# A change to a kernel

A Trainium2 kernel in raw Bass. Each change is traced through the code before it is run; then its result is given, and at the end why.

## The inputs

From the reference program:

~~~python
kernel_name = 'mk_adj_preln_d4_adj_r2_645b92'
~~~

The reference program's inputs, by name, type and shape:

~~~text
x: float32 [64, 128, 128]
adj: float32 [64, 128, 128]
L0_gnn_pool_p: float32 [128]
L0_gnn_W_ih: float32 [384, 128]
L0_gnn_W_hh: float32 [384, 128]
L0_gnn_b_ih: float32 [384]
L0_gnn_b_hh: float32 [384]
L0_gnn_W0: float32 [1, 128, 128]
L1_gnn_W_ioux: float32 [256, 128]
L1_gnn_b_ioux: float32 [256]
L1_gnn_W_iouh: float32 [256, 128]
L1_gnn_b_iouh: float32 [256]
L1_gnn_W_coux: float32 [128, 128]
L1_gnn_b_coux: float32 [128]
L1_gnn_W_couh: float32 [128, 128]
L1_gnn_b_couh: float32 [128]
L2_gnn_eps: float32 [1]
L2_gnn_W1: float32 [128, 256]
L2_gnn_b1: float32 [256]
L2_gnn_W2: float32 [256, 128]
L2_gnn_b2: float32 [128]
L3_gnn_W_rel: float32 [128, 128]
L3_gnn_b_rel: float32 [128]
L3_gnn_W_root: float32 [128, 128]
L3_gnn_ln_gamma: float32 [128]
L3_gnn_ln_beta: float32 [128]
~~~

## The kernel

This version passes the check below. Parts that the changes do not touch are left out, as marked.

~~~python
from contextlib import ExitStack
import concourse.bass as bass
from concourse import mybir
F32 = mybir.dt.float32
BF16 = mybir.dt.bfloat16
ALU = mybir.AluOpType
ACT = mybir.ActivationFunctionType
AX_X = mybir.AxisListType.X
P = 128
UN = 4
BLK = 8
GB = P // BLK
PRO = 24
RING = 2 * UN
SB = 4
LAG = 3
BAND = BLK + LAG - 1
LN_EPS = 1e-5
SMALLEST = 2.0 ** -126
def need(eng, sem, count):
    if isinstance(count, int) and count <= 0:
        return
# ... lines 23 to 43 stand in the diff
    if isinstance(t, int):
        return tile[:, t, :]
    return tile[:, bass.ds(t, 1), :].rearrange("p a d -> p (a d)")
def rows(tensor, t):
    if isinstance(t, int):
        return tensor[t, :, :]
    return tensor[bass.ds(t, 1), :, :].rearrange("a n m -> n (a m)")
def graph_layers(nc, d, out):
    x, adj = d["x"], d["adj"]
    T, N, D = x.shape
    NBLK = N // BLK
    NG = T // GB
# ... lines 56 to 60 left out
    with ExitStack() as ctx:
        def sb(name, shape):
            return ctx.enter_context(nc.sbuf_tensor(name, shape, F32))
        def sem(name):
            return ctx.enter_context(nc.semaphore(name))
        banks = [ctx.enter_context(nc.psum_tensor(f"bank{i}", [P, 512], F32)) for i in range(8)]
        ident = sb("ident", [P, P])
        below = sb("below", [P, P])
# ... lines 69 to 71 left out
        early = sb("early", [P, 13 * P + UN * 2 * P])
        w_nat = early[:, 0:13 * P].rearrange("p (i k) -> p i k", k=P)
        w_t = sb("w_t", [P, 13, P])
# ... lines 75 to 91 left out
        far_cols = NG * NG * NG * SB * BLK
        bdiag = sb("bdiag", [P, (SB + 1) * SB // 2 * T * BLK + 3 * far_cols])
        RUN = [(SB - e) * BLK for e in range(SB)]
        bd_near, o = [], 0
        for run in RUN:
            bd_near.append(bdiag[:, o:o + T * run].rearrange("p (g b i) -> p g b i", g=NG, b=GB))
            o += T * run
        bd_far = bdiag[:, o:o + 3 * far_cols].rearrange("p (c g b i) -> p c g b i", c=3, g=GB, b=SB)
# ... lines 100 to 106 left out
        st_a = sb("st_a", [P, UN, 6])
        mv_a = sb("mv_a", [P, UN, 2])
        rs_a = sb("rs_a", [P, UN, 3])
# ... lines 110 to 113 left out
        xa_s = early[:, 13 * P:13 * P + UN * 2 * P].rearrange("p (u n) -> p u n", u=UN)
# ... lines 115 to 120 left out
        zw_s = sb("zw_s", [P, P])
        omz_s = sb("omz_s", [P, P])
        m_s = sb("m_s", [P, P])
        wn_s = sb("wn_s", [P, 2, P])
        st_b = sb("st_b", [P, UN, 6])
        mv_b = sb("mv_b", [P, UN, 2])
        rs_b = sb("rs_b", [P, UN, 3])
        h_b = sb("h_b", [P, UN, D])
        s_const = sem("const_ready")
        s_wload, s_wload3 = sem("weights_loaded"), sem("stage3_weights_loaded")
        s_xload = [sem("x_head_loaded"), sem("x_rest_loaded")]
        s_wt_ps = sem("w_turned")
# ... lines 133 to 139 stand in the diff
        at_ps, at_sb = sem("at_turned"), sem("at_copied")
        stA, mvA, rsA0, rsA = sem("stats_a"), sem("mean_var_a"), sem("var_eps_a"), sem("rstd_a")
        nmA, hA = sem("mean_rstd_a"), sem("h_a_ready")
        sc_done, th_done = sem("score_ready"), sem("tanh_score_ready")
        dv = sem("row_sum_steps")
        sb_ps = sem("score_dinv_spread")
        rk, pick_done = sem("rank_steps"), sem("pick_ready")
        adjn_done = sem("adjn_ready")
        xa_ps, xa_sb = sem("xa_product"), sem("xa_copied")
        r_ps, z_ps, n_ps = sem("r_gate_sum"), sem("z_gate_sum"), sem("n_gate_sum")
        r_done, z_done, n_done = sem("r_ready"), sem("z_ready"), sem("n_ready")
        hn_done, pre_done, zo_done, m_done, w_ready, omz_done = (sem("hn_scaled"), sem("n_input_ready"), sem("zw_ready"),
                                                       sem("omz_n_ready"), sem("w_ready"), sem("omz_ready"))
        wt_ps, wn_sb = sem("w_new_turned"), sem("w_new_copied")
        out_ps, x1_done = sem("layer0_product"), sem("x1_ready")
        mask_done = sem("adjn_masked")
        cleared = sem("block_diagonals_cleared")
        stB, mvB, rsB0, rsB = sem("stats_b"), sem("mean_var_b"), sem("var_eps_b"), sem("rstd_b")
        nmB, hB = sem("mean_rstd_b"), sem("h_b_ready")
        ht_ps, ht_sb = sem("h_b_turned"), sem("h_t_ready")
        bR, bZ, bN, bAT, bSB, bXA, bW, bO = banks
# ... lines 161 to 168 stand in the diff
        rx = sb("rx", [P, T])
        terms = sb("terms", [P, 5, T])
        omz, zx, c_omz, c_zx, xp_a = (terms[:, i, :] for i in range(5))
        fresh = sb("fresh", [P, 2, T])
        t1, p1 = fresh[:, 0, :], fresh[:, 1, :]
        wide = sb("wide", [P, 2 * BLK + 1, T])
        p2, p2_far = wide[:, 0:BLK + 1, :], wide[:, BLK + 1:2 * BLK + 1, :]
        h8 = slots1[:, :, :, :]
        cnt_of = [BLK - 1 - k + (BLK if k >= BLK - LAG else 0) for k in range(BLK)]
        cf_first = [sum(cnt_of[:k]) for k in range(BLK + 1)]
        def cf(k, i):
            o = (cf_first[k] + i) * T
            return first[:, o:o + T]
        coef = early[0:T, 0:N * BAND]
        CHUNKS = N * BAND // P
        cf_turned = wide[:, 0:CHUNKS, :]
        def h32(s):
            tile = early[:, 0:GB * P] if s == 0 else xpb[:, (s - 1) * SB * BLK:s * SB * BLK, :].rearrange("p n b -> p (n b)")
# ... lines 187 to 189 left out
        def mults(n):
            return sum(1 for i in range(n + 1) if wide_rows(i) > 0)
# ... lines 192 to 201 left out
        s_near = [sem(f"near_adj{e}") for e in range(2)]
        s_far = [sem("far_adj"), sem("far_adj_last")]
        s_tp, s_ta = sem("states_turned"), sem("states_copied")
# ... lines 205 to 208 left out
        acc_banks, bank_tr, job_banks = (bAT, bSB), bXA, (bW, bO)
        JOBS = ((4, 1, 1, (0,), 1, 0), (4, 2, 1, (0,), 1, 1), (4, 3, 1, (0,), 1, 2), (4, 4, 1, (0,), 1, 3),
# ... lines 211 to 215 left out
        def even_rows(count):
            return ((0, count),) if count % GB == 0 else ((0, count // GB * GB), (count // GB * GB, count))
        def far_width(window):
            return min(SB * BLK, N - (SB * window + 1) * BLK)
        def near_last(e):
            return min(SB * (e // SB) + SB, NBLK - 1)
        def group_nodes(e):
            return max(0, e * BLK - LAG), min(N, (e + 1) * BLK - LAG)
        def far_nodes(s):
            return max(0, s * SB * BLK - LAG), (s + 1) * SB * BLK - LAG
# ... lines 226 to 258 left out
        X_LOADS = (T - PRO) // UN
# ... lines 260 to 262 left out
        def _(sp):
            sp.dma_start(x_res[:, 0:PRO, :], x[0:PRO, :, :].rearrange("t n d -> n t d")).then_inc(s_xload[0], 16)
# ... lines 265 to 268 left out
            for i, name in ((W_IH, "L0_gnn_W_ih"), (W_HH, "L0_gnn_W_hh"), (W_IX, "L1_gnn_W_ioux"),
# ... lines 270 to 281 left out
            def load_rest(t, q, u, w):
                if isinstance(t, int) and PRO + t * UN < T:
                    some = slice(PRO + t * UN, PRO + (t + 1) * UN)
                    sp.dma_start(x_res[:, some, :], x[some, :, :].rearrange("t n d -> n t d")).then_inc(s_xload[1], 16)
                if isinstance(t, int) and t == PRO - 1:
# ... lines 287 to 294 left out
                    sp.dma_start(dst, src).then_inc(s_wload3, 16)
            def load_adj(t, q, u, w):
                need(sp, at_ps, t - UN + 1)
                need(sp, adjn_done, t - UN + 1)
                src = rows(adj, t)
                sp.dma_start(adj_s[:, u, :], src).then_inc(adj_in[u], 16)
            def store_at(t, q, u, w):
                need(sp, at_sb, t + 1)
                dst = rows(at_scr, t)
                sp.dma_start(dst, pa_s[:, u, 1, :]).then_inc(at_out[u], 16)
            def store_adjn(t, q, u, w):
# ... lines 306 to 312 stand in the diff
            sp.wait_ge(s_wt_sb, 5)
            sp.dma_start(coef[:, 0:(N - 1) * BAND].rearrange("b (n i) -> b n i", i=BAND), band).then_inc(s_cts, 16)
            def load_near(e):
                if e % SB == 0 and e > 0:
                    sp.wait_ge(s_acc, e)
                n0, n1 = group_nodes(e)
                run = (near_last(e) - e) * BLK
                for b in range(GB):
                    src = bass.AP(an_scr.tensor, b * NG * N * N + n0 * N + (e + 1) * BLK,
                                  [[N, n1 - n0], [N * N, NG], [1, run]])
                    sp.dma_start(bd_near[e % SB][b:(n1 - n0) * GB:GB, :, b, 0:run], src).then_inc(s_near[e % 2], 16)
# ... lines 324 to 328 left out
            def store_states(e, count):
                n0, n1 = group_nodes(e)
                sp.wait_ge(s_ta, count)
                sp.dma_start(h_scr[n0:n1, :, :].rearrange("k (b g) d -> (k b) (g d)", g=NG),
                             h8[0:(n1 - n0) * GB, e % SB, :, :].rearrange("p g d -> p (g d)")).then_inc(s_hscr, 16)
# ... lines 334 to 344 left out
            for m in range(NBLK):
                if 0 < m < NBLK - 1:
                    load_near(m)
                for k in range(BLK):
                    n = m * BLK + k
                    if m < NBLK - 1:
# ... lines 351 to 353 left out
                    if k == BLK - LAG:
                        store_states(m, m + 1)
                        if m in (SB - 1, 2 * SB - 1, 3 * SB - 1):
                            s = m // SB
                            n0, n1 = far_nodes(s)
                            sp.wait_ge(s_hscr, 16 * (m + 1))
                            sp.wait_ge(s_zx, s * SB * BLK)
                            sp.wait_ge(out_ps, T)
                            for p0, p1 in even_rows((n1 - n0) * SB):
                                src = bass.AP(h_scr.tensor, n0 * T * D + p0 * GB * D, [[GB * D, p1 - p0], [1, GB * D]])
                                sp.dma_start(h32(s)[p0:p1, :, :].rearrange("p g d -> p (g d)"), src).then_inc(s_h32, 16)
            store_states(NBLK, NBLK + 1)
# ... lines 366 to 369 left out
            def load_x(t, q, u, w):
                need(sp, q_x2, t - UN + 1)
                sp.dma_start(h_in[:, u, :], h_scr[:, t, :] if isinstance(t, int) else
# ... lines 373 to 381 left out
            sp.wait_ge(s_hscr, 16 * (NBLK + 1))
            sp.wait_ge(s_job_read, len(JOBS))
            sp.wait_ge(s_acc, NBLK - 1)
            pipeline(sp, T, [(0, load_x), (0, load_ae), (14, load_ac), (18, store_out)])
# ... lines 386 to 388 left out
        def _(pool):
# ... lines 390 to 392 left out
            g.memset(ident[:, :], 0.0).then_inc(s_const, 1)
            g.memset(below[:, :], -SMALLEST).then_inc(s_const, 1)
            pool.wait_ge(s_const, 4)
            g.affine_select(out=ident[:, :], in_=ident[:, :], compare_op=ALU.not_equal, fill=1.0, base=0,
                            pattern=[[-1, P]], channel_multiplier=1).then_inc(s_const, 1)
            g.affine_select(out=below[:, :], in_=below[:, :], compare_op=ALU.is_gt, fill=0.0, base=0,
# ... lines 399 to 404 left out
            def rstd(mv, ve_sem, mv_sem, out_sem, rs, read=None):
                def step(t, q, u, w):
                    if u % 2 == 0:
                        return
                    if read is not None:
                        need(pool, read, t - UN + 1)
                    two = slice(u - 1, u + 1)
                    need(pool, mv_sem, t + 1)
                    g.tensor_tensor(rs[:, two, 0:1], mv[:, two, 1:2], epsc[:, 0:2].rearrange("p (a b) -> p a b", b=1),
                                    ALU.add).then_inc(ve_sem, 1)
                    need(pool, ve_sem, pairs(q, u))
                    g.tensor_tensor(rs[:, two, 1:2], rs[:, two, 0:1], mhalf[:, 0:2].rearrange("p (a b) -> p a b", b=1),
                                    ALU.pow).then_inc(out_sem, 1)
                return step
# ... lines 419 to 439 stand in the diff
                for b in range(SB):
                    for r0, r1 in even_rows(n1 - n0):
                        src = bass.AP(an_scr.tensor, b * GB * N * N + (n0 + r0) * N + (SB * window + 1) * BLK,
                                      [[N, r1 - r0], [N * N, GB], [1, width]])
                        g.dma_start(bd_far[b + r0 * SB:r1 * SB:SB, slot, :, b, 0:width], src).then_inc(done, 16)
            pool.wait_ge(cleared, 2)
            for u in range(UN):
                pool.wait_ge(s_anout[u], 16 * (T // UN))
            pool.wait_ge(s_cf[BLK - 1], 16)
            load_far(0, 1, s_far[0])
            load_far(0, 2, s_far[0])
            load_far(1, 2, s_far[0])
            pool.wait_ge(s_job_read, 4)
            load_far(0, 3, s_far[0])
            pool.wait_ge(s_job_read, 8)
            load_far(1, 3, s_far[0])
            pool.wait_ge(s_job_read, 12)
            load_far(2, 3, s_far[1])
            pool.wait_ge(s_setp, 5)
            def adj_eps(t, q, u, w):
                need(pool, q_agp, t - UN + 1)
                need(pool, in_ld[u], 32 * (q + 1))
# ... lines 462 to 469 stand in the diff
            pipeline(pool, T, [(1, adj_eps), (1, x2b), (1, r3(0)), (11, r3(2)), (8, r3(1))])
        @block.scalar
        def _(act):
            a = nc.scalar
            a.preload_act_table_set("sigmoid_and_others")
            for c in range(4):
                n = min(4, 13 - 4 * c)
                act.wait_ge(s_wt_ps, c + 1)
                a.activation(w_t[:, 4 * c:4 * c + n, :], banks[c][:, 0:n * P], ACT.Copy).then_inc(s_wt_sb, 1)
            a.activation(bcol[:, :], banks[3][:, P:P + 16], ACT.Copy).then_inc(s_wt_sb, 1)
            act.wait_ge(s_wt_sb, 5)
            a.activation(w_s[:, 0, :], w_t[:, W_0, :], ACT.Copy).then_inc(w_ready, 1)
            act.wait_ge(s_setp, 3)
            act.wait_ge(s_rpn, 1)
            def sig_r(t, q, u, w):
                need(act, r_ps, t + 1)
                need(act, hn_done, t)
                a.activation(r_s[:, :], bR[:, 0:P], ACT.Sigmoid, bias=bias[:, 0:1]).then_inc(r_done, 1)
            def sig_z(t, q, u, w):
                need(act, z_ps, t + 1)
                need(act, zo_done, t)
                a.activation(z_s[:, :], bZ[:, 0:P], ACT.Sigmoid,
                             bias=bias[:, 1:2]).then_inc(z_done, 1)
            def tanh_n(t, q, u, w):
                need(act, pre_done, t + 1)
                need(act, m_done, t)
                a.activation(n_s[:, :], pre_s[:, :], ACT.Tanh, bias=bcol[:, 2:3]).then_inc(n_done, 1)
            def copy_at(t, q, u, w):
# ... lines 498 to 501 left out
            def relu_a(t, q, u, w):
                need(act, xa_ps, t - UN + 1)
                need(act, nmA, q * 2 + u // 2 + 1)
                a.activation(h_a[:, u, :], at(x_res, t), ACT.Relu, bias=rs_a[:, u, 2:3],
                             scale=rs_a[:, u, 1:2]).then_inc(hA, 1)
            def tanh_score(t, q, u, w):
# ... lines 508 to 510 left out
            def copy_xa(t, q, u, w):
                need(act, out_ps, t - UN + 1)
                need(act, xa_ps, t + 1)
                a.activation(xa_s[:, u, :], bXA[:, 0:2 * P], ACT.Copy).then_inc(xa_sb, 1)
            def copy_wn(t, q, u, w):
# ... lines 516 to 518 left out
            def relu_b(t, q, u, w):
                need(act, ht_ps, t - UN + 1)
                need(act, nmB, q * 2 + u // 2 + 1)
                a.activation(h_b[:, u, :], at(x_res, t), ACT.Relu, bias=rs_b[:, u, 2:3],
                             scale=rs_b[:, u, 1:2]).then_inc(hB, 1)
            def copy_ht(t, q, u, w):
                need(act, wt_ps, min(t + 6, T) if isinstance(t, int) else t + 6)
                need(act, ht_ps, t + 1)
                if isinstance(t, int):
                    dst = xh[:, :, :, t:t + 1]
                else:
                    alone(act)
# ... lines 531 to 538 stand in the diff
                act.wait_ge(s_r2p, n + 1)
                a.activation(rg[:, :], bR[:, col:col + T], ACT.Sigmoid, bias=bias[:, 2:3]).then_inc(s_r2, 1)
                need(act, s_zx, n)
                act.wait_ge(s_z2p, n + 1)
                a.activation(zg[:, :], bZ[:, col:col + T], ACT.Sigmoid,
                             bias=bias[:, 3:4]).then_inc(s_z2, 1)
                need(act, s_t1, n)
                a.activation(omz, bZ[:, col:col + T], ACT.Sigmoid, scale=-1.0,
                             bias=bias[:, 5:6]).then_inc(s_omz, 1)
            def copy_states(e):
                n0, n1 = group_nodes(e)
                need(act, s_hscr, 16 * (e - SB + 1))
                need(act, s_acc, SB * (e // SB) if e < NBLK else 0)
                act.wait_ge(s_tp, e + 1)
                a.activation(h8[0:(n1 - n0) * GB, e % SB, :, :], bank_tr[0:(n1 - n0) * GB, :].rearrange(
                    "p (g d) -> p g d", d=P), ACT.Copy).then_inc(s_ta, 1)
            for n in range(N):
# ... lines 556 to 558 left out
                a.activation(hc[:, :], bN[:, k * T:(k + 1) * T], ACT.Tanh, bias=bias[:, 4:5]).then_inc(s_hc, 1)
                if k == BLK - LAG:
                    copy_states(m)
            copy_states(NBLK)
# ... lines 563 to 567 left out
            def copy_agg(t, q, u, w):
                need(act, q_hip, (t - UN + 1) // 2 if isinstance(t, int) else 2 * q + (u // 2) - 1)
# ... lines 570 to 599 left out
            pipeline(act, T, [(5, hidden), (4, copy_agg), (15, copy_y1), (14, turn_g), (3, relu2), (10, relu3),
                              (13, norm_h3)])
        @block.vector
        def _(dve):
# ... lines 604 to 607 left out
                                   op1=ALU.mult, accum_out=pn2[:, :]).then_inc(s_setp, 1)
            dve.wait_ge(s_wt_sb, 5)
            v.tensor_tensor(bias[:, 0:2], bcol[:, 0:2], bcol[:, 3:5], ALU.add)
            v.tensor_tensor(bias[:, 2:4], bcol[:, 6:8], bcol[:, 8:10], ALU.add)
            v.tensor_tensor(bias[:, 4:5], bcol[:, 10:11], bcol[:, 11:12], ALU.add).then_inc(s_setp, 1)
            dve.wait_ge(s_setp, 2)
            v.tensor_scalar(bias[:, 5:6], bias[:, 3:4], -1.0, None, ALU.mult).then_inc(s_setp, 1)
            dve.wait_ge(s_const, 7)
            def spread_of(src, st, st_sem):
                def step(t, q, u, w):
                    v.bn_stats(st[:, u, :], src(t, u)).then_inc(st_sem, 1)
                return step
# ... lines 620 to 627 stand in the diff
            def mean_rstd(mv, rs, rs_sem, h_sem, out_sem):
                def step(t, q, u, w):
                    if u % 2 == 0:
                        return
                    two = slice(u - 1, u + 1)
                    need(dve, h_sem, t - UN + 1)
                    need(dve, rs_sem, pairs(q, u))
                    v.scalar_tensor_tensor(out=rs[:, two, 2:3], in0=mv[:, two, 0:1], scalar=-1.0, in1=rs[:, two, 1:2],
                                           op0=ALU.mult, op1=ALU.mult).then_inc(out_sem, 1)
                return step
            def score_a(t, q, u, w):
                need(dve, hA, t + 1)
                v.scalar_tensor_tensor(out=junk[:, 0, :], in0=h_a[:, u, :], scalar=1.0, in1=p_bc[:, :], op0=ALU.mult,
                                       op1=ALU.mult, accum_out=score[:, u, :]).then_inc(sc_done, 1)
            def stats_a(t, q, u, w):
                if isinstance(t, int):
                    dve.wait_ge(s_xload[t >= PRO], 16 if t < PRO else 16 * X_LOADS)
                elif not xload[0]:
                    dve.wait_ge(s_xload[1], 16 * X_LOADS)
                spread_of(lambda t, u: at(x_res, t), st_a, stA)(t, q, u, w)
            def row_sum(t, q, u, w):
# ... lines 649 to 652 left out
                v.tensor_reduce(dsum[:, u - 1:u + 1, 0:1], adj_s[:, u - 1:u + 1, :], AX_X, ALU.add).then_inc(dv, 1)
            def no_zero(t, q, u, w):
# ... lines 655 to 658 left out
                v.scalar_tensor_tensor(out=d[:, :, 1:2], in0=d[:, :, 0:1], scalar=0.0, in1=d[:, :, 0:1],
                                       op0=ALU.is_equal, op1=ALU.add).then_inc(dv, 1)
            def inverse(t, q, u, w):
# ... lines 662 to 666 left out
            def zero_kept(t, q, u, w):
# ... lines 668 to 674 left out
            def rank(t, q, u, w):
                need(dve, sb_ps, t + 1)
                v.scalar_tensor_tensor(out=junk[:, 1, :], in0=bSB[:, 0:P], scalar=score[:, u, :], in1=below[:, :],
                                       op0=ALU.subtract, op1=ALU.is_gt, accum_out=cnt[:, u, :]).then_inc(rk, 1)
            def scale_adj(t, q, u, w):
# ... lines 680 to 682 left out
            def rank3(t, q, u, w):
# ... lines 684 to 688 left out
            def gate_n(t, q, u, w):
                need(dve, n_ps, t + 1)
                need(dve, r_done, t + 1)
                v.scalar_tensor_tensor(out=hn_s[:, :], in0=bN[:, P:2 * P],
                                       scalar=bcol[:, 5:6], in1=r_s[:, :],
                                       op0=ALU.add, op1=ALU.mult).then_inc(hn_done, 1)
            def gate_n2(t, q, u, w):
                need(dve, hn_done, t + 1)
                v.tensor_tensor(pre_s[:, :], hn_s[:, :], bN[:, 0:P],
                                ALU.add).then_inc(pre_done, 1)
            def new_w(t, q, u, w):
                need(dve, omz_done, t + 1)
                need(dve, n_done, t + 1)
                v.tensor_tensor(m_s[:, :], omz_s[:, :], n_s[:, :], ALU.mult).then_inc(m_done, 1)
            def new_w2(t, q, u, w):
                need(dve, zo_done, t + 1)
                need(dve, wt_ps, t - 1)
                need(dve, m_done, t + 1)
                v.tensor_tensor(w_s[:, (u + 1) % 2, :], m_s[:, :], zw_s[:, :], ALU.add).then_inc(w_ready, 1)
            def x1(t, q, u, w):
                need(dve, out_ps, t + 1)
# ... lines 710 to 723 stand in the diff
                s_cts, 1)
            adds, added = [0], [0]
            def add_rows(to, rows_, done, count):
                n1 = to + rows_.shape[1]
                need(dve, done, count[0])
                v.tensor_tensor(xpb[:, to:n1, :], xpb[:, to:n1, :], rows_, ALU.add).then_inc(done, 1)
                count[0] += 1
            def add_wide(n):
                dve.wait_ge(s_p2, mults(n))
                if n % BLK in (0, 1, BLK - 1):
                    need(dve, s_acc_read, added[0])
# ... lines 735 to 742 left out
            for n in range(N):
# ... lines 744 to 754 left out
                if n < N - 1:
# ... lines 756 to 763 left out
                    v.tensor_tensor(xp_a, xpb[:, n + 1, :], c_zx, ALU.add).then_inc(s_xa, 1)
# ... lines 765 to 770 left out
                    v.tensor_tensor(state_and_next(n), terms[:, 1:5:3, :], fresh[:, :, :], ALU.add).then_inc(s_h, 1)
                else:
# ... lines 773 to 777 left out
                    v.tensor_tensor(h_t[:, n, :], t1, zx, ALU.add).then_inc(s_h, 1)
# ... lines 779 to 790 left out
                for item, (m0, k0, parts, sources, window, quarter) in enumerate(JOBS):
                    if (m0, k0 + parts - 1) == (m, k):
                        first_node, width = (SB * window + 1) * BLK, far_width(window)
                        dst = xpb[:, first_node:first_node + width, quarter:T:SB]
                        dve.wait_ge(s_job, item + 1)
                        need(dve, s_job_read, item)
                        v.tensor_tensor(dst, dst, job_banks[item % 2][:, 0:width * GB].rearrange("p (n b) -> p n b", b=GB),
                                        ALU.add).then_inc(s_job_read, 1)
            dve.wait_ge(s_wload3, 16 * NW3)
            v.tensor_scalar(eps1[:, :], eps1[:, :], 1.0, None, ALU.add).then_inc(s_setp, 1)
            dve.wait_ge(s_setp, 4)
            v.tensor_scalar(eye_eps[:, :], ident[:, :], eps1[:, 0:1], None, ALU.mult).then_inc(s_setp, 1)
            def x2(t, q, u, w):
# ... lines 804 to 806 left out
                v.tensor_tensor(x2_s[:, u, :], at(x_res, t), h_in[:, u, :], ALU.add).then_inc(q_x2, 1)
            def x3(t, q, u, w):
# ... lines 809 to 812 left out
                v.tensor_tensor(x3_s[:, u, :], at(x_res, t), (banks[2], banks[6])[u % 2][:, 0:P],
                                ALU.add).then_inc(q_x3, 1)
            def spread3(i, src, ready):
                def step(t, q, u, w):
                    need(dve, ready, t + 1)
                    v.bn_stats(st3[:, i, u, :], src[:, u, :]).then_inc(q_st[i], 1)
                return step
            def aggregate3(i):
                return aggregate(st3[:, i, :, :], mv3[:, i, :, :], q_st[i], q_mv[i])
            def finish_a(t, q, u, w):
                need(dve, q_cvp, t + 1)
                v.tensor_tensor(cb_s[:, u, :], banks[4 + u % 2][:, P:2 * P], brel_bc[:, :], ALU.add).then_inc(q_cb, 1)
            def finish_b(t, q, u, w):
# ... lines 826 to 828 left out
                v.scalar_tensor_tensor(out=o_s[:, u, :], in0=cb_s[:, u, :], scalar=0.0, in1=at(x_res, t),
                                       op0=ALU.max, op1=ALU.add).then_inc(q_o, 1)
            def x3h(t, q, u, w):
                need(dve, q_h3, t + 1)
                v.tensor_tensor(at(x_res, t), x3_s[:, u, :], h3_s[:, u, :], ALU.add).then_inc(q_x3h, 1)
            def nm3(i, h_sem):
                return mean_rstd(mv3[:, i, :, :], rs3[:, i, :, :], q_rs[i], h_sem, q_nm[i])
            pipeline(dve, T, [(1, x2), (8, x3), (11, x3h), (1, spread3(0, x2_s, q_x2)), (2, nm3(0, q_h2)), (9, nm3(1, q_h3)),
# ... lines 837 to 840 left out
        def _(pe):
            mm, turn = nc.tensor.matmul, nc.tensor.transpose
            pe.wait_ge(s_wload, 16 * NW)
            pe.wait_ge(s_const, 7)
            for i in range(13):
                ins = turn(banks[i // 4][:, (i % 4) * P:(i % 4 + 1) * P], w_nat[:, i, :], ident[:, :])
                if i % 4 == 3:
                    ins.then_inc(s_wt_ps, 1)
            turn(banks[3][:, P:P + 16], b_nat[:, :], ident[0:16, 0:16]).then_inc(s_wt_ps, 1)
            pe.wait_ge(s_wt_sb, 5)
            def add(out_, l, r, start=False):
                return mm(out_, l, r, start=start, stop=True, skip_group_check=True)
            def turn_adj(t, q, u, w):
                need(pe, at_sb, t)
                need(pe, adj_in[u], 16 * (q + 1))
                turn(bAT[:, 0:P], adj_s[:, u, :], ident[:, :]).then_inc(at_ps, 1)
            def spread(t, q, u, w):
                need(pe, adjn_done, t)
                need(pe, sc_done, t + 1)
                need(pe, dv, 4 * pairs(q, u))
                turn(bSB[:, 0:P], score[:, u, :].to_broadcast([P, P]), ident[:, :])
                turn(bSB[:, P:2 * P], dsum[:, u, 3:4].to_broadcast([P, P]), ident[:, :]).then_inc(sb_ps, 1)
            def pick_rows(t, q, u, w):
                need(pe, xa_sb, t)
                need(pe, hA, t + 1)
                need(pe, at_sb, t + 1)
# ... lines 867 to 877 stand in the diff
                add(bN[:, P:2 * P], w_t[:, W_HH + 2, :], w_s[:, u % 2, :]).then_inc(n_ps, 1)
                add(bZ[:, 0:P], w_t[:, W_HH + 1, :], w_s[:, u % 2, :]).then_inc(z_ps, 1)
            def turn_w(t, q, u, w):
                need(pe, wn_sb, t)
                need(pe, ht_sb, t - 5)
                need(pe, w_ready, t + 2)
                turn(bW[:, 0:P], w_s[:, (u + 1) % 2, :], ident[:, :]).then_inc(wt_ps, 1)
            def layer0(t, q, u, w):
                need(pe, x1_done, t)
                need(pe, wn_sb, t + 1)
                mm(bO[:, 0:P], xa_s[:, u, P:2 * P], wn_s[:, u % 2, :], start=True, stop=True).then_inc(out_ps, 1)
            def turn_h(t, q, u, w):
                need(pe, ht_sb, t)
                need(pe, wn_sb, min(t + 5, T) if isinstance(t, int) else t + 5)
                need(pe, hB, t + 1)
                need(pe, mask_done, t + 1)
                turn(bW[:, P:2 * P], h_b[:, u, :], ident[:, :])
                mm(bW[:, 2 * P:3 * P], h_b[:, u, :], ring(w), start=True, stop=True).then_inc(ht_ps, 1)
            def coef_turns(t, q, u, w):
                if isinstance(t, int) and t == T - 1:
                    pe.wait_ge(s_cts, 16)
                    pe.wait_ge(adjn_done, T)
                    pe.wait_ge(at_sb, T)
                    pe.wait_ge(pick_done, T)
                    for c in range(CHUNKS):
# ... lines 903 to 910 stand in the diff
                    j == 0)
            def turn_group(e):
                n0, n1 = group_nodes(e)
                pe.wait_ge(s_h, n1)
                need(pe, s_ta, e)
                for gg in range(NG):
                    ins = turn(bank_tr[0:(n1 - n0) * GB, gg * P:(gg + 1) * P], states[:, n0 * T + gg:n1 * T:NG],
                               ident[:, :])
                ins.then_inc(s_tp, 1)
            def near(e, target, groups):
                n0, n1 = group_nodes(e)
                kk = (n1 - n0) * GB
                cols = slice((target - e - 1) * BLK, (target - e) * BLK)
                for gg in groups:
                    opens = e == (target - 1) // SB * SB and gg == 0
                    if opens:
                        need(pe, s_acc_read, 3 * (target - 2))
                    if opens and target < 3:
                        pe.wait_ge(s_cts, 17)
# ... lines 930 to 946 stand in the diff
                            if 2 in sources:
                                pe.wait_ge(s_far[1], 16 * SB)
                            pe.wait_ge(s_h32, 16 * (max(sources) + 2))
                        for s, i in products[part * len(products) // parts:(part + 1) * len(products) // parts]:
                            n0, n1 = far_nodes(s)
                            kk = (n1 - n0) * SB
                            ins = add(job_banks[item % 2][:, 0:width * GB].rearrange(
                                "p (n b i) -> p i b n", b=SB, i=SB)[:, i, :, :], h32(s)[0:kk, quarter + SB * i, :],
                                bd_far[0:kk, FAR_SLOT[s, window], quarter + SB * i, :, 0:width],
# ... lines 956 to 961 stand in the diff
            pe.wait_ge(pre_done, T)
            own(bR, W_IX, 0, 0)
            own(bZ, W_IX + 1, 0, 0)
            add(bR[:, 0:T], w_t[:, W_IH1, :], xpb[:, 0, :]).then_inc(s_r2p, 1)
            add(bZ[:, 0:T], w_t[:, W_IH1 + 1, :], xpb[:, 0, :]).then_inc(s_z2p, 1)
# ... lines 967 to 1000 stand in the diff
                if k in (1, 3, 5, 7):
                    pe.wait_ge(s_omz, n + 1)
                    own(bZ, W_IX + 1, *((m, k // 2 + 1) if k < BLK - 1 else (m + 1, 0)))
                pe.wait_ge(s_xa, nxt)
                add(r_col, w_t[:, W_IH1, :], xp_a)
                pe.wait_ge(s_p1, nxt)
                add(r_col, w_t[:, W_IH1, :], p1).then_inc(s_r2p, 1)
                pe.wait_ge(s_h, nxt)
                add(z_col, w_t[:, W_IH1 + 1, :], xpb[:, nxt, :]).then_inc(s_z2p, 1)
            turn_group(NBLK)
            pe.wait_ge(s_ta, NBLK + 1)
            pe.wait_ge(s_hc, N)
            pe.wait_ge(s_wload3, 16 * NW3)
            def aggregate(t, q, u, w):
                need(pe, q_ags, t - 1)
                need(pe, q_h2, t + 1)
                need(pe, q_ae, t + 1)
                mm((banks[0], banks[7])[u % 2][:, 0:P], h2_s[:, u, :], ae_s[:, u, :], start=True,
                   stop=True).then_inc(q_agp, 1)
            def mlp_in(t, q, u, w):
# ... lines 1021 to 1025 left out
                mm(banks[1][:, 0:2 * P], w1[:, 0, :], two, start=True, stop=True)
                mm(banks[1][:, 2 * P:4 * P], w1[:, 1, :], two, start=True, stop=True).then_inc(q_hip, 1)
            def mlp_out(t, q, u, w):
                need(pe, q_x3, t - 1)
                need(pe, q_his, 4 * q + 2 * (u // 2) + 2)
                bank = (banks[2], banks[6])[u % 2]
                col = slice((u % 2) * P, (u % 2 + 1) * P)
                mm(bank[:, 0:P], hid_s[:, u // 2, 0, col], w2[:, 0, :], start=True, stop=False)
                mm(bank[:, 0:P], hid_s[:, u // 2, 1, col], w2[:, 1, :], start=False, stop=True).then_inc(q_w2p, 1)
            def turn_n3(t, q, u, w):
                need(pe, q_g3, t)
                need(pe, q_n3, t + 1)
                turn(banks[3][:, 0:P], n3_s[:, u, :], ident[:, :]).then_inc(q_n3p, 1)
            def rel_root(t, q, u, w):
                need(pe, q_cb, t - 1)
                need(pe, q_g3, t + 1)
                add(banks[4 + u % 2][:, 0:2 * P], g3_s[:, u, :], wrr[:, :, :].rearrange("p c n -> p (c n)"),
                    True).then_inc(q_y1p, 1)
            def conv(t, q, u, w):
                need(pe, q_y1, t + 1)
                need(pe, ac_ld[u], 16 * (q + 1))
                add(banks[4 + u % 2][:, P:2 * P], ac_in[:, u, :], y1_s[:, u, :]).then_inc(q_cvp, 1)
            pipeline(pe, T, [(5, mlp_in), (8, mlp_out), (4, aggregate), (15, rel_root), (14, turn_n3), (16, conv)])
# ... lines 1049 to 1067 left out
~~~

## The check

Each version is built for the chip and then run in the instruction-level simulator with its race detector on. The run must end, and the outputs must be finite and agree with the reference within bounds. A version can fail by a data race, a semaphore race, a deadlock, NaN or inf, wrong values, a read of memory that it has not written, or a refusal by the build. The simulator fills memory that was never written with NaN and refuses most reads of bytes that still belong to an earlier tile.

## Change 1, to the kernel above

~~~diff
--- before.py
+++ after.py
@@ -23,21 +23,11 @@
     eng.wait_ge(sem, count)
 def pipeline(eng, total, steps):
     last = max(lag for lag, _ in steps)
-    def one(s, su, q):
+    for s in range(total + last):
         for lag, step in steps:
-            if q is None:
-                t = s - lag
-                if 0 <= t < total:
-                    step(t, t // UN, t % UN, t % RING)
-            else:
-                step(q * UN + (su - lag), q + (su - lag) // UN, (su - lag) % UN, (su - lag) % RING)
-    for s in range(PRO):
-        one(s, 0, None)
-    with eng.Fori(PRO // UN // 2, total // UN // 2) as trip:
-        for su in range(2 * UN):
-            one(None, su, trip * 2)
-    for s in range(total, total + last):
-        one(s, 0, None)
+            t = s - lag
+            if 0 <= t < total:
+                step(t, t // UN, t % UN, t % RING)
 def pairs(q, u):
     return q * 2 + u // 2 + 1
 def at(tile, t):
@@ -133,7 +123,6 @@
         s_wt_sb = sem("w_turned_copied")
         s_setp = sem("setup_vector_step")
         s_rpn = sem("pool_norm_ready")
-        s_alone = sem("lone_wait")
         adj_in = [sem(f"adj_in{i}") for i in range(UN)]
         at_out = [sem(f"at_out{i}") for i in range(UN)]
         s_anout = [sem(f"adjn_stored{i}") for i in range(UN)]
@@ -161,8 +150,6 @@
         def ring(w):
             return slots1[:, w % UN, 2 + w // UN, :]
         W_IH, W_HH, W_0, W_IX, W_IH1, W_CX, W_CH = 0, 3, 6, 7, 9, 11, 12
-        def alone(eng):
-            eng.sem_inc(s_alone, 1)
         rg = sb("rg", [P, T])
         zg = sb("zg", [P, T])
         hc = sb("hc", [P, T])
@@ -306,7 +293,7 @@
                 need(sp, adjn_done, t + 1)
                 dst = rows(an_scr, t)
                 sp.dma_start(dst, an_s[:, u, :]).then_inc(s_anout[u], 16)
-            pipeline(sp, T, [(0, load_adj), (0, load_rest), (4, store_at), (6, store_adjn)])
+            pipeline(sp, T, [(6, store_at), (2, load_adj), (0, load_rest), (6, store_adjn)])
             for u in range(UN):
                 sp.wait_ge(s_anout[u], 16 * (T // UN))
             band = bass.AP(an_scr.tensor, 1, [[N * N, T], [N + 1, N - 1], [1, BAND]])
@@ -419,21 +406,17 @@
             def mask_adj(t, q, u, w):
                 need(pool, ht_ps, t - RING + 1)
                 need(pool, adjn_done, t + 1)
-                if not isinstance(t, int):
-                    alone(pool)
                 g.affine_select(out=ring(w), in_=an_s[:, u, :], compare_op=ALU.is_ge, fill=0.0, base=0,
                                 pattern=[[-1, P]], channel_multiplier=1).then_inc(mask_done, 1)
             def one_minus_z(t, q, u, w):
                 need(pool, m_done, t)
                 need(pool, z_done, t + 1)
-                if not isinstance(t, int):
-                    alone(pool)
                 g.tensor_scalar(omz_s[:, :], z_s[:, :], -1.0, 1.0, ALU.mult, ALU.add).then_inc(omz_done, 1)
             def gate_z(t, q, u, w):
                 need(pool, w_ready, t + 1)
                 g.tensor_tensor(zw_s[:, :], z_s[:, :], w_s[:, u % 2, :], ALU.mult).then_inc(zo_done, 1)
-            pipeline(pool, T, [(8, one_minus_z), (8, gate_z), (2, rstd(mv_a, rsA0, mvA, rsA, rs_a)),
-                               (11, rstd(mv_b, rsB0, mvB, rsB, rs_b, hB)), (7, mask_adj)])
+            pipeline(pool, T, [(8, gate_z), (8, one_minus_z), (11, rstd(mv_b, rsB0, mvB, rsB, rs_b, hB)),
+                               (0, rstd(mv_a, rsA0, mvA, rsA, rs_a)), (8, mask_adj)])
             def load_far(s, window, done):
                 n0, n1 = far_nodes(s)
                 slot, width = FAR_SLOT[s, window], far_width(window)
@@ -462,8 +445,6 @@
                 g.tensor_tensor(ae_s[:, u, :], ae_in[:, u, :], eye_eps[:, :], ALU.add).then_inc(q_ae, 1)
             def x2b(t, q, u, w):
                 need(pool, q_x2, t + 1)
-                if not isinstance(t, int):
-                    alone(pool)
                 g.tensor_tensor(at(x_res, t), x2_s[:, u, :], b2_bc[:, :], ALU.add).then_inc(q_x2b, 1)
             def r3(i):
                 return rstd(mv3[:, i, :, :], q_ve[i], q_mv[i], q_rs[i], rs3[:, i, :, :])
@@ -531,8 +512,8 @@
                     dst = xh[:, :, :, bass.ds(t, 1)]
                 a.activation(dst, bW[:, P:3 * P].rearrange("p (c n a) -> p c n a", c=2, a=1),
                              ACT.Copy).then_inc(ht_sb, 1)
-            pipeline(act, T, [(8, sig_r), (8, sig_z), (5, tanh_score), (8, tanh_n), (3, copy_at), (6, copy_xa),
-                              (9, copy_wn), (4, relu_a), (13, relu_b), (14, copy_ht)])
+            pipeline(act, T, [(8, sig_r), (4, copy_at), (8, sig_z), (5, tanh_score), (13, relu_b), (8, tanh_n), (9, copy_wn),
+                              (4, relu_a), (6, copy_xa), (14, copy_ht)])
             def gates(n):
                 col = n % BLK * T
                 need(act, s_rx, n)
@@ -620,8 +601,6 @@
             def aggregate(st, mv, st_sem, mv_sem):
                 def step(t, q, u, w):
                     need(dve, st_sem, t + 1)
-                    if not isinstance(t, int):
-                        alone(dve)
                     v.bn_aggr(mv[:, u, :], st[:, u, :]).then_inc(mv_sem, 1)
                 return step
             xload = [False]
@@ -710,14 +689,11 @@
                 v.tensor_tensor(at(x_res, t), at(x_res, t), bO[:, 0:P], ALU.add).then_inc(x1_done, 1)
             def stats_b(t, q, u, w):
                 need(dve, x1_done, t + 1)
-                if not isinstance(t, int):
-                    alone(dve)
                 spread_of(lambda t, u: at(x_res, t), st_b, stB)(t, q, u, w)
-            pipeline(dve, T, [(8, gate_n), (8, gate_n2), (5, rank), (2, aggregate(st_a, mv_a, stA, mvA)),
-                              (12, mean_rstd(mv_b, rs_b, rsB, hB, nmB)), (8, new_w),
-                              (3, mean_rstd(mv_a, rs_a, rsA, hA, nmA)), (8, new_w2), (3, row_sum),
-                              (5, scale_adj), (10, x1), (3, no_zero), (5, rank3), (1, stats_a), (3, inverse),
-                              (10, stats_b), (4, score_a), (3, zero_kept), (10, aggregate(st_b, mv_b, stB, mvB))])
+            pipeline(dve, T, [(8, gate_n), (0, stats_a), (8, gate_n2), (5, rank), (5, scale_adj), (10, x1), (8, new_w), (3, no_zero),
+                              (0, aggregate(st_a, mv_a, stA, mvA)), (2, mean_rstd(mv_a, rs_a, rsA, hA, nmA)), (8, new_w2),
+                              (3, inverse), (10, stats_b), (4, score_a), (2, row_sum), (3, zero_kept),
+                              (11, mean_rstd(mv_b, rs_b, rsB, hB, nmB)), (10, aggregate(st_b, mv_b, stB, mvB)), (5, rank3)])
             dve.wait_ge(s_ctp, 1)
             v.tensor_copy(cf_turned[:, 0:8, :], bAT[:, :].rearrange("p (c b) -> p c b", b=T))
             v.tensor_copy(cf_turned[:, 8:CHUNKS, :], bSB[:, 0:(CHUNKS - 8) * T].rearrange("p (c b) -> p c b", b=T)).then_inc(
@@ -867,11 +843,12 @@
                 need(pe, pick_done, t + 1)
                 mm(bXA[:, 0:2 * P], h_a[:, u, :], pa_s[:, u, :, :].rearrange("p c n -> p (c n)"),
                    start=True, stop=True).then_inc(xa_ps, 1)
-            def gru_in(t, q, u, w):
-                need(pe, xa_sb, t + 1)
-                for bank, done, w in ((bR, r_done, W_IH), (bZ, z_done, W_IH + 1), (bN, pre_done, W_IH + 2)):
+            def gru_in(bank, done, w_i):
+                def step(t, q, u, w):
+                    need(pe, xa_sb, t + 1)
                     need(pe, done, t)
-                    add(bank[:, 0:P], w_t[:, w, :], xa_s[:, u, 0:P], True)
+                    add(bank[:, 0:P], w_t[:, w_i, :], xa_s[:, u, 0:P], True)
+                return step
             def gru_state(t, q, u, w):
                 need(pe, w_ready, t + 1)
                 add(bR[:, 0:P], w_t[:, W_HH, :], w_s[:, u % 2, :]).then_inc(r_ps, 1)
@@ -903,8 +880,16 @@
                         bank = (bAT, bSB)[c // 8]
                         ins = turn(bank[:, c % 8 * T:(c % 8 + 1) * T], coef[:, c * P:(c + 1) * P], ident[0:T, 0:T])
                     ins.then_inc(s_ctp, 1)
-            pipeline(pe, T, [(8, gru_state), (10, layer0), (6, pick_rows), (5, spread), (14, turn_h), (9, turn_w),
-                             (3, turn_adj), (7, gru_in), (13, coef_turns)])
+            def unread(count):
+                for _ in range(count):
+                    mm(bank_tr[:, 0:P], ident[:, :], below[:, :], start=True, stop=True)
+            def drain(t, q, u, w):
+                if isinstance(t, int) and t >= T - 8:
+                    pe.wait_ge(xa_sb, T)
+                    unread(4 if t >= T - 6 else 2)
+            pipeline(pe, T, [(8, gru_state), (5, spread), (10, layer0), (3, turn_adj), (14, turn_h), (9, turn_w), (7, gru_in(bR, r_done, W_IH)),
+                             (6, pick_rows), (7, gru_in(bZ, z_done, W_IH + 1)), (7, gru_in(bN, pre_done, W_IH + 2)),
+                             (13, coef_turns), (14, drain)])
             def own(bank, w, m, j):
                 n0 = m * BLK + 2 * j
                 add(bank[:, 2 * j * T:(2 * j + 2) * T], w_t[:, w, :], h_t[:, n0:n0 + 2, :].rearrange("p n b -> p (n b)"),
@@ -930,17 +915,21 @@
                     ins = add(acc_banks[target % 2][:, :].rearrange("p (i b g) -> p g b i", g=NG, i=BLK)[:, gg, :, :],
                               h8[0:kk, e % SB, gg, :], bd_near[e % SB][0:kk, gg, :, cols], opens)
                 return ins
-            def busy_slots(m, k):
-                own_terms = 1 if k in (0, 2, 4, BLK - 1) else 0
-                near_terms = 3 if 1 <= k < BLK - LAG and 3 * (k - 1) < 4 * (m % SB) and m < NBLK - 1 else 0
-                far_terms = 2 if any(m == job[0] and job[1] <= k < job[1] + job[2] for job in JOBS) else 0
-                return own_terms + near_terms + far_terms
-            def far(m, k):
+            EARLY = (2, 2, 2, 2, 3, 1, 0, 0)
+            def near_early(m, k, gap):
+                todo = [(e, gg) for e in range(m - m % SB, m) for gg in range(NG)]
+                o, count = sum(EARLY[:k]), EARLY[k]
+                ahead = count // 2 if k < 4 else max(count - 1, 0)
+                todo = todo[o:o + ahead] if gap == 0 else todo[o + ahead:o + count]
+                for e, gg in todo if m < NBLK - 1 else ():
+                    near(e, m + 1, (gg,))
+                return len(todo)
+            def far(m, k, gap):
                 for item, (m0, k0, parts, sources, window, quarter) in enumerate(JOBS):
                     if m == m0 and k0 <= k < k0 + parts:
                         width = far_width(window)
                         products = [(s, i) for s in sources for i in range(SB)]
-                        part = k - k0
+                        parts, part = 2 * parts, 2 * (k - k0) + gap
                         if part == 0:
                             need(pe, s_job_read, item - 1)
                             pe.wait_ge(s_far[0], 16 * SB * (8 if window == 3 else 5))
@@ -956,6 +945,8 @@
                                 (s, i) == products[0])
                         if part == parts - 1:
                             ins.then_inc(s_job, 1)
+                        return 1
+                return 0
             pe.wait_ge(ht_sb, T)
             pe.wait_ge(x1_done, T)
             pe.wait_ge(z_done, T)
@@ -967,34 +958,39 @@
             for n in range(N):
                 m, k = n // BLK, n % BLK
                 goes_on = m < NBLK - 1
+                filled = near_early(m, k, 0) + far(m, k, 0)
                 if k < BLK // 2:
                     need(pe, s_hc, n)
                     own(bN, W_CX, m, k)
+                    filled += 1
                 if k == BLK - LAG:
                     turn_group(m)
-                if k == BLK - 2 and goes_on:
+                    filled += 2
+                if k == BLK - 2:
                     pe.wait_ge(s_ta, m + 1)
-                    pe.wait_ge(s_near[m % 2], 16 * GB * (m // 2 + 1))
-                    near(m, m + 1, (0, 1))
+                    if goes_on:
+                        pe.wait_ge(s_near[m % 2], 16 * GB * (m // 2 + 1))
+                        near(m, m + 1, (0, 1))
+                        filled += 2
+                unread(2 - filled)
                 pe.wait_ge(s_rx, n + 1)
                 add(bN[:, k * T:(k + 1) * T], w_t[:, W_CH, :], rx[:, :]).then_inc(s_c2p, 1)
                 if n == N - 1:
                     break
+                filled = near_early(m, k, 1) + far(m, k, 1)
                 if k == BLK - 1:
                     own(bR, W_IX, m + 1, 0)
+                    filled += 2
                 elif k in (0, 2, 4):
                     own(bR, W_IX, m, k // 2 + 1)
-                if 1 <= k < BLK - LAG and goes_on:
-                    early = [(e, gg) for e in range(m - m % SB, m) for gg in range(NG)]
-                    for e, gg in early[3 * (k - 1):3 * k]:
-                        near(e, m + 1, (gg,))
-                far(m, k)
+                    filled += 1
+                else:
+                    filled += 1
                 if k == BLK - 2 and goes_on:
                     near(m, m + 1, (2, 3)).then_inc(s_acc, 1)
-                if k not in (BLK - LAG, BLK - 2):
-                    need(pe, s_ta, m + (k == BLK - 1))
-                    for _ in range(2 - busy_slots(m, k)):
-                        mm(bank_tr[:, 0:P], ident[:, :], below[:, :], start=True, stop=True)
+                    filled += 2
+                if k != BLK - LAG:
+                    unread(2 - filled if n > 0 else 10)
                 nxt = n + 1
                 col = nxt % BLK * T
                 r_col, z_col = bR[:, col:col + T], bZ[:, col:col + T]
~~~

### Trace

1. Hunks in order.
 - `pipeline`: fully unrolled, `t` always an int.
 - `s_alone` and `alone`: removed with their increments. A call in the `else` arm of `copy_ht` remains.
 - SP list: `store_at` 6 (was 4), `load_adj` 2 (was 0). Touches `adj_s`, `pa_s`.
 - Pool: `alone` removed from `mask_adj` and `one_minus_z`. List now `gate_z` 8, `one_minus_z` 8, `rstd` b 11, `rstd` a 0 (was 2), `mask_adj` 8 (was 7). Touches `z_s`, `zw_s`, `omz_s`, `rs_a`, `rs_b`, `slots1`.
 - `x2b`: `alone` removed.
 - Act list: reordered, lags kept.
 - `aggregate` and `stats_b`: `alone` removed.
 - DVE list: `stats_a` 0, `aggregate` a 0, `mean_rstd` a 2, `row_sum` 2, `mean_rstd` b 11, reordered.
 - PE: `gru_in` split per bank, `unread` and `drain` added, list reordered.
 - PE recurrence: `near_early`, two-gap `far`, dummy matmuls.

2. `pipeline`. For `s` in `range(total + last)`, each step runs once for every `t` from 0 to T-1 with `u = t % 4` and `w = t % 8`. The old prologue, loop and tail covered the same range. The leftover `alone(act)` sits in the `else` of `isinstance(t, int)`, so it is never reached and the missing name does not matter.

3. SP. At step 10, `store_at(4)` waits `at_sb` 5, `load_adj(8)` waits `at_ps` 5 and `adjn_done` 5, and `store_adjn(4)` waits `adjn_done` 5. Each refers to item 4, whose load was issued at step 6. Item 4 therefore cannot be blocked by SP step 10. `load_rest` keeps lag 0.

4. Pool, `gate_z`. Its full body is `need(pool, w_ready, t + 1)`, then `g.tensor_tensor(zw_s[:, :], z_s[:, :], w_s[:, u % 2, :], ALU.mult)`. It reads `z_s`, written by Act in `sig_z`: `a.activation(z_s[:, :], bZ[:, 0:P], ACT.Sigmoid, ...).then_inc(z_done, 1)`. Which wait orders the read after the write? Before the change `one_minus_z(t)` came first in the same Pool step, with `need(pool, z_done, t + 1)`, and Pool's later instruction inherited that wait. Now `gate_z(t)` comes first.

5. First trip by hand. At Pool step 8, `gate_z(0)` waits `w_ready >= 1`. That increment is Act's copy of `W_0` into `w_s[:, 0, :]`, before Act's pipeline starts. Pool's earlier waits in the pipeline are those of `rstd` a for items 0 to 7, on `mvA` and `rsA0`. `mvA` 8 comes from DVE step 7, where `gate_n` has not begun because `gate_n(0)` is at step 8. None of these implies `z_done` 1. Act issues `sig_z(0)` after `need(act, z_ps, 1)` and `need(act, zo_done, 0)`, and the second is no wait. Read and write of `z_s` are unordered.

6. Middle trip, t = 20. `gate_z(20)` waits `w_ready` 21, produced by `new_w2(19)`. The last `z_done` Pool has waited for is 20, from `one_minus_z(19)`. `z_done` 21 needs `z_ps` 21, which comes from `gru_state(20)`, itself waiting `w_ready` 21. So `z_s` for item 20 is written only after the very event that releases `gate_z(20)`. Could `w_ready` imply it through another path? No: it is upstream of it. In the other direction, `sig_z(20)` waits `zo_done` 20, which is `gate_z(19)`, not `gate_z(20)`. Nothing orders the pair in either direction. The last trip, t = 63, is the same with `w_ready` 64 and `z_done` 63. The engines have independent instruction streams and synchronise only by semaphores, as the Trainium skill's architecture overview states, so this is a data race on `z_s`.

7. Does the swap cause a hang instead? `gate_z(t)` needs only `w_ready` t+1. `one_minus_z(t)` needs `m_done` t and `z_done` t+1. `new_w(t)` on DVE needs `omz_done` t+1, issued before Pool's `rstd` a of the same step. DVE reaches `aggregate` a(s) after `new_w(s-8)`, and Pool's `rstd` a(s) follows `one_minus_z(s-8)`. No cycle is found there.

8. `rstd` a at lag 0, overwriting `rs_a`. Pool writes `rs[:, two, 1:2]` for items 6 and 7 after `need(pool, mv_sem, 8)`. Act's `relu_a(3)` reads `scale=rs_a[:, u, 1:2]` in slot 3. Is `hA` 4 implied by `mvA` 8? `aggregate` a(7) is at DVE step 7. The last `score_a` before it is `score_a(2)` at step 6, waiting `hA` 3. `score_a(3)` stands later in step 7. `mean_rstd` a(5) at step 7 also follows `aggregate`, and it asks only for `hA` 2. The argument list passes no `read`, so `rstd` has no guard of its own. `rank(2)` waits `sb_ps` 3, from `spread(2)` with `sc_done` 3. PE's `pick_rows(1)`, the latest one before it, waits `hA` 2.

9. With the old lag 2, `aggregate` a(7) was at DVE step 9 and `score_a(4)` had run at step 8 with `hA` 5, so the slot was free. The new distance leaves item 3 unordered: a second write-after-read race on `rs_a`, by the printed waits. Some DVE bodies (`row_sum`, `no_zero`) are omitted, so this one is ranked below step 6.

10. Act order. `sig_z(s-8)` follows `copy_at(s-4)`. `turn_adj(s-4)` runs on PE at step s-1, so there is no circular wait. `relu_b` at 13 needs `nmB`, from DVE lag 11 with Pool lag 11 behind DVE `aggregate` b lag 10. That closes.

11. PE `gru_in`. Each of the three closures waits `xa_sb` t+1 and its own `done` count t. `gru_state(t-1)` is first in the same PE step, so `r_done`, `z_done` and `pre_done` t can be met. Renaming `w` to `w_i` changes no index, and each bank is opened with start before the `gru_state` adds.

12. `drain` and `unread` write `bank_tr`, which is `bXA`, columns 0:P. `drain` waits `xa_sb` T first, so the last `copy_xa` is complete. In the recurrence, dummies after `turn_group` must follow its copy. At k = 5 after the turn, `filled` is at least 2, and the second `unread` is skipped there. At k = 6, `pe.wait_ge(s_ta, m + 1)` precedes any dummy. That closes, for m = 7 too, since the wait left the `goes_on` test.

13. `near_early`. `EARLY` sums to 12, matching at most 3 earlier groups times 4. At k = 0 the first product waits `s_acc_read` through `opens`. `far` doubles `parts` and splits the products over two gaps, with `s_job` incremented once in the last part. No earlier failure appears here.

14. Weighing. The certain fault is `gate_z` reading `z_s` ahead of its only ordering wait. The missing edge holds for every t on every schedule. If the read at t = 0 precedes the write, it would take unwritten bytes, but whether it does depends on timing, while the unordered pair does not. The `rs_a` overwrite is a further race. With the race detector on, the forecast is a data race on `z_s` between Pool and Act.

Verdict before the run: it fails with a data race (chance of passing: 3 in 100).

### Result

The version failed with a data race.

~~~text
RaceCondition: Single-core race (core 0)
WRITE(rs_a) without proper synchronization with prior op READ(rs_a) which is Activation instruction #11, but this WRITE is only synchronized with Activation instructions through #8.
Prior Instruction I-3162 : ACT Activation wait:S[mean_rstd_a]>=1 out=[dt.float32@first_set+1152:[[3328, 128], [1, 128]]] in=[dt.float32@x_res_set+128:[[8192, 128], [1, 128]], dt.float32@rs_a_set+5:[[12, 128], [1, 1]], dt.float32@rs_a_set+4:[[12, 128], [1, 1]], 0] func=ActivationFunctionType.Relu  update:S[h_a_ready]++1
Current Instruction I-1613 :  PL TensorTensor wait:S[var_eps_a]>=3 out=[dt.float32@rs_a_set+1:[[12, 128], [3, 2]]] in=[dt.float32@rs_a_set:[[12, 128], [3, 2]], dt.float32@mhalf_set:[[2, 128], [1, 2]]] op=AluOpType.pow  update:S[rstd_a]++1
~~~

## Trying a fix

Step 8 found it, one pair earlier: I-1613's `pow` for items 4 and 5 overwrites slots 0 and 1; I-3162 is `relu_a(1)` reading slot 1. Lag 0 needs `hA`, which `rstd` accepts as `read`. Step 6's `z_s` race also needs `z_done` inside `gate_z`.

~~~diff
--- before.py
+++ after.py
@@ -414,8 +414,9 @@
                 g.tensor_scalar(omz_s[:, :], z_s[:, :], -1.0, 1.0, ALU.mult, ALU.add).then_inc(omz_done, 1)
             def gate_z(t, q, u, w):
+                need(pool, z_done, t + 1)
                 need(pool, w_ready, t + 1)
                 g.tensor_tensor(zw_s[:, :], z_s[:, :], w_s[:, u % 2, :], ALU.mult).then_inc(zo_done, 1)
             pipeline(pool, T, [(8, gate_z), (8, one_minus_z), (11, rstd(mv_b, rsB0, mvB, rsB, rs_b, hB)),
-                               (0, rstd(mv_a, rsA0, mvA, rsA, rs_a)), (8, mask_adj)])
+                               (0, rstd(mv_a, rsA0, mvA, rsA, rs_a, hA)), (8, mask_adj)])
             def load_far(s, window, done):
                 n0, n1 = far_nodes(s)
~~~

At t = 5 Pool now waits `hA` 2, which covers `relu_a(0)` and `relu_a(1)`; later pairs follow alike. `gate_z(t)` waits for `sig_z(t)`, which itself needs only `gate_z(t-1)`. The new risk is a circular wait: Pool step s needs Act's `relu_a(s-4)`, whose `nmA` pair comes from Pool step s-4, so none appears. Left-out waits and the reordered recurrence could still hide a second fault. Chance of passing: 77 in 100.

The patched version passed the check.

The run confirms the `hA` wait on `rs_a` and finds no race on `z_s`; neither hunk was tested alone, and the patched version was not run on a chip. It cures both faults. `gate_z` gives up running ahead of `sig_z`. The forecast says `sig_z(t)` "needs only `gate_z(t-1)`"; it also has `need(act, z_ps, t + 1)`.

## Why change 1 failed

Engines have independent streams and order accesses only by semaphores, as the Trainium skill's architecture overview states. A slot that another engine reads may be rewritten only after waits that, directly or through other engines, cover its last reader. Before the change, `aggregate` a at lag 2 ran after enough `score_a` waits to cover it, and `one_minus_z` waited `z_done` ahead of `gate_z`. A chip could apply a later item's scale to an earlier one, so it can be harmed.

The trace in hindsight. The verdict, a data race, was right. The trace put the wrong buffer first: steps 6 and 14 rest the verdict on `z_s`, while the message names `rs_a`. Steps 8 and 9 hold the reported cause.

Step 8 is false in "PE's `pick_rows(1)`, the latest one before it, waits `hA` 2". In PE step 7, `spread` stands ahead of `pick_rows`, so the latest is `pick_rows(0)`, waiting `hA` 1. The conclusion stands. Step 1 is false in "Act list: reordered, lags kept": `copy_at` went from lag 3 to lag 4, which step 10 does use. It has no part in this failure. Step 12 is false in "for m = 7 too, since the wait left the `goes_on` test": at m = 7 `goes_on` holds, so that wait stood there before. The block that gains the wait is the last one, m = `NBLK - 1`. Its conclusion on the dummies stands.

Step 9 left `row_sum` and `no_zero` open as left-out lines; "only synchronized with Activation instructions through #8" settles that for the named pair. The `z_s` race was not reported, but step 6 derives it from printed lines. The patched version has neither race.

To carry over. When a producer's lag is shortened over a ring of slots, recount for each reuse which reader count the producer's waits really imply, because the only guard may have been a wait that another engine made before it released the producer.
